# A change to a kernel

A Trainium2 kernel in Tile for eight cores. Each change is traced through the code before it is run; then its result is given, and at the end why.

## The inputs

From the reference program:

~~~python
kernel_name = 'mk_conv_preact_d1_conv_nchw512_d28a3c'
_drawn_inputs = setup_float32
def setup_float32(seed: int = 0):
    np.random.seed(seed)
    _w = jnp.asarray
    def _rec_inputs():
        import jax
        import jax.numpy as jnp
        _gk = jax.random.key(0)
        x = -0.0002928 + 1 * jax.random.normal(jax.random.fold_in(_gk, 1), (4, 512, 64, 32), jnp.float32)
        return x
    x = _rec_inputs()
    def _L0_conv_setup():
        import jax, jax.numpy as jnp
        import numpy as np
        HEADS = 8
        EPS = 1e-05
        def _layernorm(x, gamma, beta):
            mu = jnp.mean(x, axis=-1, keepdims=True)
            var = jnp.var(x, axis=-1, keepdims=True)
            return (x - mu) * jax.lax.rsqrt(var + EPS) * gamma + beta
        key = jax.random.key(0)
        ks = jax.random.split(key, 4)
        dim = 512
        x = jax.random.normal(ks[0], (4, dim, 64, 32), dtype=jnp.float32)
        w_qkv = jax.random.normal(ks[1], (dim, 3 * dim), dtype=jnp.float32) * dim ** (-0.5)
        b_qkv = jnp.zeros((3 * dim,), jnp.float32)
        w_out = jax.random.normal(ks[2], (dim, dim), dtype=jnp.float32) * dim ** (-0.5)
        b_out = jnp.zeros((dim,), jnp.float32)
        gamma1 = jnp.ones((dim,), jnp.float32)
        beta1 = jnp.zeros((dim,), jnp.float32)
        gamma2 = jnp.ones((dim,), jnp.float32)
        beta2 = jnp.zeros((dim,), jnp.float32)
        return {'x': x, 'w_qkv': w_qkv, 'b_qkv': b_qkv, 'w_out': w_out, 'b_out': b_out, 'gamma1': gamma1, 'beta1': beta1, 'gamma2': gamma2, 'beta2': beta2}
    _L0_conv_all = _L0_conv_setup()
    _L0_conv_in = {k: v for k, v in _L0_conv_all.items() if k in ('w_qkv', 'b_qkv', 'w_out', 'b_out', 'gamma1', 'beta1', 'gamma2', 'beta2', )}
    del _L0_conv_all
    return {
        "x": x,
        "L0_conv_w_qkv": _L0_conv_in["w_qkv"],
        "L0_conv_b_qkv": _L0_conv_in["b_qkv"],
        "L0_conv_w_out": _L0_conv_in["w_out"],
        "L0_conv_b_out": _L0_conv_in["b_out"],
        "L0_conv_gamma1": _L0_conv_in["gamma1"],
        "L0_conv_beta1": _L0_conv_in["beta1"],
        "L0_conv_gamma2": _L0_conv_in["gamma2"],
        "L0_conv_beta2": _L0_conv_in["beta2"],
    }
def setup_float32(seed=0):
    import zlib
    import numpy as np
    out = dict(_drawn_inputs(seed))
    spreads = {'L0_conv_b_qkv': (0.0, 0.1),
     'L0_conv_b_out': (0.0, 0.1),
     'L0_conv_gamma1': (1.0, 0.2),
     'L0_conv_beta1': (0.0, 0.1),
     'L0_conv_gamma2': (1.0, 0.2),
     'L0_conv_beta2': (0.0, 0.1)}
    factors = {}
    for name, (base, spread) in spreads.items():
        noise = np.random.default_rng([zlib.crc32(name.encode()), seed]).standard_normal(out[name].shape)
        drawn = base * np.exp(spread * noise) if base else spread * noise
        out[name] = jnp.asarray(drawn.astype(out[name].dtype))
    for name, factor in factors.items():
        out[name] = (out[name] * factor).astype(out[name].dtype)
    return out
def setup_inputs():
    return {k: jnp.asarray(v).astype(jnp.bfloat16) for k, v in setup_float32(0).items()}
~~~

## The kernel

This version passes the check below. Lines that stand in the diff are not repeated here, as marked.

~~~python
from concourse import bass, mybir
from concourse.masks import make_identity
from concourse.replica_groups import get_cc_xor_peer_info
F32 = mybir.dt.float32
BF16 = mybir.dt.bfloat16
ACT = mybir.ActivationFunctionType
OP = mybir.AluOpType
ENG = mybir.EngineType
# ... lines 9 to 20 stand in the diff
    return {"x": (("core_a", "core_b"), None, "hbm", None)}
def kernel(tc, ins, outs):
    nc = tc.nc
    out = outs[0]
    x_d = ins["x"][0].rearrange("c f t -> c (f t)")
    out_d = out.rearrange("b (t p) f w -> b p t (f w)", p=128)
# ... lines 27 to 54 stand in the diff
        stat_r = cp.tile([128, CT, 2], F32, name="stat_r")
# ... lines 56 to 67 stand in the diff
                for arm in tc.SwitchCoreId([ENG.Pool], n=128):
                    peer = get_cc_xor_peer_info(arm.logical, 1)
                    n = peer.peer_dma_mask.bit_count()
# ... lines 71 to 88 stand in the diff
                                    pattern=[[-16, 8], [0, 16]], channel_multiplier=1)
            nc.gpsimd.affine_select(out=gmat[:], in_=gmat[:], compare_op=OP.is_ge, fill=0.0, base=15,
# ... lines 91 to 314 stand in the diff
~~~

## The check

Each version is built for the chip and then run in the instruction-level simulator with its race detector on. The run must end, and the outputs must be finite and agree with the reference within bounds. A version can fail by a data race, a semaphore race, a deadlock, NaN or inf, wrong values, a read of memory that it has not written, or a refusal by the build. The simulator fills memory that was never written with NaN and refuses most reads of bytes that still belong to an earlier tile. Tile gives a tile its slot at its first write; tiles of one tag take their slots in the order in which the code first writes them, while other ready work may be reordered; a deadlock over slots is found when the kernel is built.

## Change 1, to the kernel above

~~~diff
--- before.py
+++ after.py
@@ -9,12 +9,13 @@
 C = 512
 CT = 4
 TOK = 1024
-H = 8
 DH = 64
 NP = 4
 KT = 8
-QC = 256
-NQC = 4
+NL = 4
+LW = TOK // NL
+CHUNKS = [(0, 256), (256, 256), (512, 256), (768, 128), (896, 128)]
+NC_ = len(CHUNKS)
 GROUPS = [list(range(8))]
 SCALE = DH ** -0.5
 def input_shard_spec():
@@ -27,28 +28,28 @@
     with (
         tc.tile_pool(name="const", bufs=1) as cp,
         tc.tile_pool(name="work", bufs=2) as wp,
-        tc.tile_pool(name="pt", bufs=5) as ptp,
+        tc.tile_pool(name="pt", bufs=12) as ptp,
         tc.tile_pool(name="sc", bufs=3, space=bass.MemoryType.PSUM) as scp,
         tc.tile_pool(name="acc", bufs=1, space=bass.MemoryType.PSUM) as accp,
         tc.tile_pool(name="tmp", bufs=1, space=bass.MemoryType.PSUM) as tmpp,
     ):
         x_sb = cp.tile([128, CT, TOK], BF16, name="x_sb")
         xh = cp.tile([128, CT, TOK], BF16, name="xh")
-        res = cp.tile([128, CT, TOK], BF16, name="res")
+        res = x_sb
         wraw = cp.tile([128, CT, 3 * C], BF16, name="wraw")
         wg = cp.tile([128, CT, 3 * C], BF16, name="wg")
         woraw = cp.tile([128, CT, C], BF16, name="woraw")
-        wo = wraw[:, :, 0:C]
+        wo = cp.tile([128, CT, C], BF16, name="wo")
         vecs = cp.tile([28, 128], BF16, name="vecs")
         vt = cp.tile([128, 28], F32, name="vt")
         vtb = cp.tile([128, 28], BF16, name="vtb")
         bvb = cp.tile([128, C], BF16, name="bvb")
         vbias = cp.tile([128, C], BF16, name="vbias")
-        b1bc = cp.tile([128, CT, 128], BF16, name="b1bc")
         qb = cp.tile([128, NP], F32, name="qb")
         cvec = cp.tile([128, CT], F32, name="cvec")
         ident = cp.tile([128, 128], BF16, name="ident")
-        ones = cp.tile([128, 128], BF16, name="ones")
+        ones = cp.tile([128, 512], BF16, name="ones")
+        onec = cp.tile([128, 128], BF16, name="onec")
         gmat = cp.tile([128, 128], F32, name="gmat")
         eps = cp.tile([128, 1], F32, name="eps")
         stat = cp.tile([128, CT, 2], F32, name="stat")
@@ -56,12 +57,13 @@
         ks = [[cp.tile([128, TOK], BF16, name=f"k{s}_{p}") for p in range(NP)] for s in "or"]
         vs = [[cp.tile([128, KT, 2, DH + 1], BF16, name=f"v{s}_{p}") for p in range(NP)] for s in "or"]
         qs = [cp.tile([128, TOK], BF16, name=f"q_{p}") for p in range(NP)]
-        fin = [cp.tile([128, CT, QC], BF16, name=f"fin{i}") for i in range(NQC)]
-        allf = [cp.tile([128, 8, CT, QC], BF16, name=f"allf{i}") for i in range(NQC)]
+        o_sb = [cp.tile([128, w // 128, C], BF16, name=f"osb{i}") for i, (_, w) in enumerate(CHUNKS)]
+        fin = [cp.tile([128, CT, w], BF16, name=f"fin{i}") for i, (_, w) in enumerate(CHUNKS)]
+        allf = [cp.tile([128, 7, CT, w], BF16, name=f"allf{i}") for i, (_, w) in enumerate(CHUNKS)]
         shared = [stat_r[:]] + [t[:] for t in ks[1]] + [t[:] for t in vs[1]] + [t[:] for t in allf]
         nc.scalar.preload_act_table_set("natural_log_exp_and_others")
-        with tc.collective(replica_groups=GROUPS, sems=1 + 2 * NP + NQC, shared_outs=shared) as cc:
-            s_stat, *rest = cc.sems
+        with tc.collective(replica_groups=GROUPS, sems=2 + 2 * NP + NC_, shared_outs=shared) as cc:
+            s_stat, s_k0b, *rest = cc.sems
             s_k, s_v, s_o = rest[:NP], rest[NP:2 * NP], rest[2 * NP:]
             def to_sibling(dst, src, sem):
                 n = 0
@@ -71,18 +73,37 @@
                     cc.remote_dma(dst, src, remote_sem=sem, pid=peer.peer_pid,
                                   routing_id=peer.peer_routing_id, dma_engine_mask=peer.peer_dma_mask)
                 cc.wait_inc(sem, n, acquire=[dst])
-            for t in range(CT):
-                nc.sync.dma_start(out=x_sb[:, t, :], in_=x_d[128 * t:128 * (t + 1), :])
-            for i, n in enumerate(("gamma1", "beta1", "gamma2", "beta2", "b_out")):
+            def to_rank0(ci):
+                q0, w = CHUNKS[ci]
+                for arm in tc.SwitchCoreId([ENG.Pool, ENG.SP], n=128):
+                    r = arm.logical % 8
+                    base = arm.logical - r
+                    if r:
+                        peer = get_cc_xor_peer_info(arm.logical, r)
+                        cc.remote_dma(allf[ci][:, r - 1], fin[ci][:], remote_sem=s_o[ci], pid=peer.peer_pid,
+                                      routing_id=peer.peer_routing_id, dma_engine_mask=peer.peer_dma_mask)
+                    else:
+                        n = sum(get_cc_xor_peer_info(base + i, i).peer_dma_mask.bit_count() for i in range(1, 8))
+                        nc.sync.dma_start(out=out_d[0, :, :, q0:q0 + w], in_=fin[ci][:])
+                        cc.wait_inc(s_o[ci], n, acquire=[allf[ci][:]])
+                        for i in range(1, 8):
+                            off = TOK * (i % 2) + q0
+                            nc.sync.dma_start(out=out_d[i // 2, :, :, off:off + w], in_=allf[ci][:, i - 1])
+            for eng, t in ((nc.sync, 0), (nc.scalar, 3), (nc.sync, 1), (nc.scalar, 2)):
+                eng.dma_start(out=x_sb[:, t, :], in_=x_d[128 * t:128 * (t + 1), :])
+            wq_d = ins["L0_conv_w_qkv"].rearrange("(t p) f -> p t f", p=128)
+            for i, n in ((0, "gamma1"), (1, "beta1")):
                 nc.scalar.dma_start(out=vecs[4 * i:4 * i + 4, :], in_=ins["L0_conv_" + n].rearrange("(t p) -> t p", p=128))
             nc.scalar.dma_start(out=vecs[20:24, :], in_=ins["L0_conv_b_qkv"][0:C].rearrange("(t p) -> t p", p=128))
-            nc.vector.memset(ones[:], 1.0)
-            nc.vector.memset(eps[:], 1e-5)
-            wq_d = ins["L0_conv_w_qkv"].rearrange("(t p) f -> p t f", p=128)
             for j in (1, 0, 2):
                 nc.sync.dma_start(out=wraw[:, :, C * j:C * (j + 1)], in_=wq_d[:, :, C * j:C * (j + 1)])
+            for i, n in ((2, "gamma2"), (3, "beta2"), (4, "b_out")):
+                nc.sync.dma_start(out=vecs[4 * i:4 * i + 4, :], in_=ins["L0_conv_" + n].rearrange("(t p) -> t p", p=128))
+            nc.sync.dma_start(out=bvb[:], in_=ins["L0_conv_b_qkv"][2 * C:3 * C].unsqueeze(0).partition_broadcast(128))
             nc.sync.dma_start(out=woraw[:], in_=ins["L0_conv_w_out"].rearrange("(t p) f -> p t f", p=128))
-            nc.sync.dma_start(out=bvb[:], in_=ins["L0_conv_b_qkv"][2 * C:3 * C].unsqueeze(0).partition_broadcast(128))
+            nc.vector.memset(ones[:], 1.0)
+            nc.vector.memset(onec[:], 1.0 / C)
+            nc.vector.memset(eps[:], 1e-5)
             make_identity(nc, ident[:])
             nc.gpsimd.memset(gmat[:], 1.0 / 32.0)
             nc.gpsimd.affine_select(out=gmat[:], in_=gmat[:], compare_op=OP.is_ge, fill=0.0, base=0,
@@ -91,224 +112,303 @@
                                     pattern=[[16, 8], [0, 16]], channel_multiplier=-1)
             for p in range(NP):
                 nc.gpsimd.memset(vs[0][p][:, :, :, DH:DH + 1], 1.0)
-            pv = tmpp.tile([128, 28], BF16, name="tmp")
-            nc.tensor.transpose(pv[:, 0:24], vecs[0:24, :], ident[0:24, 0:24])
-            nc.vector.tensor_copy(vtb[:, 0:24], pv[:, 0:24])
-            nc.vector.tensor_copy(vt[:, 0:24], vtb[:, 0:24])
             gam1, bet1, gam2, bet2, bo, bq = (vt[:, 4 * i:4 * i + 4] for i in range(6))
             bet1b, bet2b = vtb[:, 4:8], vtb[:, 12:16]
-            for t in range(CT):
-                bs = wp.tile([128, 2, 6], F32, name="bs", bufs=4)
-                for j in range(2):
-                    nc.vector.bn_stats(bs[:, j, :], x_sb[:, t, 512 * j:512 * (j + 1)])
-                nc.vector.bn_aggr(stat[:, t, :], bs[:])
-            msq = wp.tile([128, CT], F32, name="msq")
-            nc.vector.tensor_tensor(msq[:], stat[:, :, 0], stat[:, :, 0], OP.mult)
-            nc.vector.tensor_tensor(stat[:, :, 1], stat[:, :, 1], msq[:], OP.add)
-            to_sibling(stat_r[:], stat[:], s_stat)
-            ssum = wp.tile([128, CT, 2], F32, name="ssum")
-            nc.vector.tensor_tensor(ssum[:], stat[:], stat_r[:], OP.add)
-            gp = tmpp.tile([128, CT, 2], F32, name="tmp")
-            nc.tensor.matmul(gp[:].rearrange("p a b -> p (a b)"), gmat[:], ssum[:].rearrange("p a b -> p (a b)"), start=True, stop=True)
-            gs = wp.tile([128, CT, 2], F32, name="gs")
-            nc.vector.tensor_copy(gs[:], gp[:])
-            gv = wp.tile([128, CT], F32, name="gv")
-            nc.vector.tensor_tensor(gv[:], gs[:, :, 0], gs[:, :, 0], OP.mult)
-            nc.vector.tensor_tensor(gv[:], gs[:, :, 1], gv[:], OP.subtract)
-            ga = cp.tile([128, CT], F32, name="ga")
-            gd = cp.tile([128, CT], F32, name="gd")
-            nc.scalar.activation(ga[:], gv[:], ACT.Ln, bias=eps[:])
-            nc.scalar.activation(ga[:], ga[:], ACT.Exp, scale=-0.5)
-            nc.vector.scalar_tensor_tensor(gd[:], gs[:, :, 0], -1.0, ga[:], OP.mult, OP.mult)
-            for j in (1, 0):
+            def tmp_ps(shape=(128, 512), dt=F32):
+                return tmpp.tile(list(shape), dt, name="tmp")
+            def scale_w(j, p0, p1, eng):
                 for t in range(CT):
-                    nc.gpsimd.tensor_scalar(wg[:, t, C * j:C * (j + 1)], wraw[:, t, C * j:C * (j + 1)], gam1[:, t:t + 1], None, OP.mult)
-            for t in range(CT):
-                nc.scalar.activation(wg[:, t, 2 * C:3 * C], wraw[:, t, 2 * C:3 * C], ACT.Copy, scale=gam1[:, t:t + 1])
-            for t in range(CT):
-                nc.scalar.activation(b1bc[:, t, :], ones[:], ACT.Copy, scale=bet1[:, t:t + 1])
-            bp = scp.tile([128, 1024], F32, name="sc")
-            for m in range(NP):
-                for t in range(CT):
-                    nc.tensor.matmul(bp[:, m:m + 1], wraw[:, t, 128 * m:128 * (m + 1)], bet1b[:, t:t + 1], start=t == 0, stop=t == CT - 1)
-            for t in range(CT):
-                nc.tensor.matmul(bp[:, 512:1024], b1bc[:, t, :], wraw[:, t, 2 * C:3 * C], start=t == 0, stop=t == CT - 1)
-            nc.vector.tensor_tensor(qb[:], bp[:, 0:NP], bq, OP.add)
-            nc.vector.tensor_tensor(vbias[:], bp[:, 512:1024], bvb[:], OP.add)
-            for j in range(2):
-                cs = slice(512 * j, 512 * (j + 1))
-                gt = wp.tile([128, CT, 512], BF16, name="gt", bufs=1)
-                for t in range(CT):
-                    nc.vector.tensor_scalar(gt[:, t, :], x_sb[:, t, cs], ga[:, t:t + 1], gd[:, t:t + 1], OP.mult, OP.add)
-                st = scp.tile([128, 1024], F32, name="sc")
-                for t in range(CT):
-                    g2 = wp.tile([128, 512], BF16, name="g2", bufs=2)
-                    nc.vector.tensor_tensor(g2[:], gt[:, t, :], gt[:, t, :], OP.mult)
-                    nc.tensor.matmul(st[:, 0:512], ones[:], gt[:, t, :], start=t == 0, stop=t == CT - 1)
-                    nc.tensor.matmul(st[:, 512:1024], ones[:], g2[:], start=t == 0, stop=t == CT - 1)
-                mu = wp.tile([128, 512], BF16, name="mu")
-                m2 = wp.tile([128, 512], F32, name="m2", bufs=1)
-                rr = wp.tile([128, 512], BF16, name="rr")
-                nc.scalar.activation(mu[:], st[:, 0:512], ACT.Copy, scale=1.0 / C)
-                nc.scalar.activation(m2[:], st[:, 0:512], ACT.Square, scale=1.0 / C)
-                nc.vector.scalar_tensor_tensor(m2[:], st[:, 512:1024], 1.0 / C, m2[:], OP.mult, OP.subtract)
-                nc.scalar.activation(m2[:], m2[:], ACT.Ln, bias=eps[:])
-                nc.scalar.activation(rr[:], m2[:], ACT.Exp, scale=-0.5)
-                for t in range(CT):
-                    xc = wp.tile([128, 512], BF16, name="xc", bufs=2)
-                    nc.vector.tensor_tensor(xc[:], gt[:, t, :], mu[:], OP.subtract)
-                    nc.vector.tensor_tensor(xh[:, t, cs], xc[:], rr[:], OP.mult)
-            def k_piece(p, j, ps):
-                for t in range(CT):
-                    nc.tensor.matmul(ps, wg[:, t, C + 128 * p:C + 128 * (p + 1)], xh[:, t, 512 * j:512 * (j + 1)], start=t == 0, stop=t == CT - 1)
-                nc.vector.tensor_copy(ks[0][p][:, 512 * j:512 * (j + 1)], ps)
-                if j == 1:
-                    to_sibling(ks[1][p][:], ks[0][p][:], s_k[p])
-            def q_piece(p, j, ps):
-                for t in range(CT):
-                    nc.tensor.matmul(ps, wg[:, t, 128 * p:128 * (p + 1)], xh[:, t, 512 * j:512 * (j + 1)], start=t == 0, stop=t == CT - 1)
-                nc.vector.tensor_scalar(qs[p][:, 512 * j:512 * (j + 1)], ps, qb[:, p:p + 1], None, OP.add)
-            def v_piece(p, j, ps):
-                for i in range(4):
-                    tt = 4 * j + i
-                    for t in range(CT):
-                        nc.tensor.matmul(ps[:, 128 * i:128 * (i + 1)], xh[:, t, 128 * tt:128 * (tt + 1)],
-                                         wg[:, t, 2 * C + 128 * p:2 * C + 128 * (p + 1)], start=t == 0, stop=t == CT - 1)
-                psv = ps.rearrange("p (i d) -> p i d", i=4)
-                for hh in range(2):
-                    vb = vbias[:, 128 * p + 64 * hh:128 * p + 64 * hh + 64].unsqueeze(1).to_broadcast([128, 4, 64])
-                    nc.vector.tensor_tensor(vs[0][p][:, 4 * j:4 * j + 4, hh, 0:DH], psv[:, :, 64 * hh:64 * hh + 64], vb, OP.add)
-                if j == 1:
-                    to_sibling(vs[1][p][:], vs[0][p][:], s_v[p])
-            def tmp_ps():
-                return tmpp.tile([128, 512], F32, name="tmp")[:]
-            s0 = scp.tile([128, 1024], F32, name="sc")
-            k_piece(0, 0, s0[:, 0:512])
-            q_piece(0, 0, s0[:, 512:1024])
-            s1 = scp.tile([128, 1024], F32, name="sc")
-            k_piece(0, 1, s1[:, 0:512])
-            v_piece(0, 0, s1[:, 512:1024])
-            v_piece(0, 1, tmp_ps())
-            o_sb = {}
-            def finish_chunk(qc):
-                osb = o_sb[qc]
-                on = wp.tile([128, 2, C], BF16, name="on")
-                onT = wp.tile([128, CT, QC], BF16, name="onT")
-                def ln2():
-                    mv = wp.tile([128, 2, 2], F32, name="mv")
+                    cs = slice(C * j + 128 * p0, C * j + 128 * p1)
+                    if eng is nc.scalar:
+                        nc.scalar.activation(wg[:, t, cs], wraw[:, t, cs], ACT.Copy, scale=gam1[:, t:t + 1])
+                    else:
+                        eng.tensor_scalar(wg[:, t, cs], wraw[:, t, cs], gam1[:, t:t + 1], None, OP.mult)
+            def warm(n):
+                ps = tmp_ps()
+                for _ in range(n):
+                    nc.tensor.matmul(ps[:], ones[:, 0:128], ones[:], start=True, stop=True)
+            with tc.manual_schedule(engines={ENG.PE, ENG.Activation}):
+                for t in range(3):
+                    bs = wp.tile([128, 2, 6], F32, name="bs", bufs=3)
+                    for j in range(2):
+                        nc.vector.bn_stats(bs[:, j, :], x_sb[:, t, 512 * j:512 * (j + 1)])
+                    nc.vector.bn_aggr(stat[:, t, :], bs[:])
+                junk = wp.tile([128, TOK], BF16, name="junk", bufs=1)
+                nc.scalar.activation(junk[:], x_sb[:, 3, :], ACT.Copy, scale=1.0 / TOK, accum_out=stat[:, 3, 0:1])
+                nc.scalar.activation(junk[:], x_sb[:, 3, :], ACT.Square, scale=1.0 / 32.0, accum_out=stat[:, 3, 1:2])
+                msq = wp.tile([128, 3], F32, name="msq", bufs=1)
+                nc.vector.tensor_tensor(msq[:], stat[:, 0:3, 0], stat[:, 0:3, 0], OP.mult)
+                nc.vector.tensor_tensor(stat[:, 0:3, 1], stat[:, 0:3, 1], msq[:], OP.add)
+                to_sibling(stat_r[:], stat[:], s_stat)
+                def put_vecs(a, b):
+                    pv = tmp_ps((128, 28), BF16)
+                    nc.tensor.transpose(pv[:, 0:b], vecs[0:b, :], ident[0:b, 0:b])
+                    nc.vector.tensor_copy(vtb[:, a:b], pv[:, a:b])
+                    nc.vector.tensor_copy(vt[:, a:b], vtb[:, a:b])
+                pv8 = tmp_ps((128, 28), BF16)
+                nc.tensor.transpose(pv8[:, 0:8], vecs[0:8, :], ident[0:8, 0:8])
+                nc.vector.tensor_copy(vtb[:, 0:8], pv8[:, 0:8])
+                nc.vector.tensor_copy(vt[:, 0:8], vtb[:, 0:8])
+                warm(8)
+                scale_w(1, 0, 1, nc.scalar)
+                scale_w(0, 0, 1, nc.scalar)
+                warm(8)
+                ssum = wp.tile([128, CT, 2], F32, name="ssum", bufs=1)
+                nc.vector.tensor_tensor(ssum[:], stat[:], stat_r[:], OP.add)
+                gp = tmp_ps((128, CT, 2))
+                nc.tensor.matmul(gp[:].rearrange("p a b -> p (a b)"), gmat[:], ssum[:].rearrange("p a b -> p (a b)"), start=True, stop=True)
+                gs = wp.tile([128, CT, 2], F32, name="gs", bufs=1)
+                nc.vector.tensor_copy(gs[:], gp[:])
+                gv = wp.tile([128, CT], F32, name="gv", bufs=1)
+                nc.vector.tensor_tensor(gv[:], gs[:, :, 0], gs[:, :, 0], OP.mult)
+                nc.vector.tensor_tensor(gv[:], gs[:, :, 1], gv[:], OP.subtract)
+                ga = cp.tile([128, CT], F32, name="ga")
+                gd = cp.tile([128, CT], F32, name="gd")
+                nc.scalar.activation(ga[:], gv[:], ACT.Ln, bias=eps[:])
+                nc.scalar.activation(ga[:], ga[:], ACT.Exp, scale=-0.5)
+                nc.vector.scalar_tensor_tensor(gd[:], gs[:, :, 0], -1.0, ga[:], OP.mult, OP.mult)
+                warm(6)
+                ln = {}
+                def ln_sums(j):
+                    cs = slice(LW * j, LW * (j + 1))
+                    gt = wp.tile([128, CT, LW], BF16, name="gt")
+                    g2 = wp.tile([128, CT, LW], BF16, name="g2")
+                    for t in range(CT):
+                        nc.vector.tensor_scalar(gt[:, t, :], x_sb[:, t, cs], ga[:, t:t + 1], gd[:, t:t + 1], OP.mult, OP.add)
+                        nc.scalar.activation(g2[:, t, :], x_sb[:, t, cs], ACT.Square, scale=ga[:, t:t + 1], bias=gd[:, t:t + 1])
+                    st = tmp_ps((128, 2, LW))
+                    for t in range(CT):
+                        nc.tensor.matmul(st[:, 0, :], onec[:], gt[:, t, :], start=t == 0, stop=t == CT - 1)
+                    for t in range(CT):
+                        nc.tensor.matmul(st[:, 1, :], onec[:], g2[:, t, :], start=t == 0, stop=t == CT - 1)
+                    mu = wp.tile([128, LW], BF16, name="mu")
+                    m2 = wp.tile([128, LW], F32, name="m2")
+                    rr = wp.tile([128, LW], BF16, name="rr")
+                    nc.scalar.activation(m2[:], st[:, 0, :], ACT.Square)
+                    nc.vector.tensor_copy(mu[:], st[:, 0, :])
+                    nc.vector.tensor_tensor(m2[:], st[:, 1, :], m2[:], OP.subtract)
+                    nc.scalar.activation(m2[:], m2[:], ACT.Ln, bias=eps[:])
+                    nc.scalar.activation(rr[:], m2[:], ACT.Exp, scale=-0.5)
+                    xc = wp.tile([128, CT, LW], BF16, name="xc")
+                    for t in range(CT):
+                        nc.vector.tensor_tensor(xc[:, t, :], gt[:, t, :], mu[:], OP.subtract)
+                    ln[j] = (xc, rr)
+                def kq0(j):
+                    xc, rr = ln[j]
+                    cs = slice(LW * j, LW * (j + 1))
+                    ps = scp.tile([128, 1024], F32, name="sc")
+                    for i, off in ((0, C), (1, 0)):
+                        for t in range(CT):
+                            nc.tensor.matmul(ps[:, 512 * i:512 * i + LW], wg[:, t, off:off + 128], xc[:, t, :], start=t == 0, stop=t == CT - 1)
+                    nc.vector.tensor_tensor(ks[0][0][:, cs], ps[:, 0:LW], rr[:], OP.mult)
+                    nc.vector.tensor_tensor(qs[0][:, cs], ps[:, 512:512 + LW], rr[:], OP.mult)
+                    nc.vector.tensor_scalar(qs[0][:, cs], qs[0][:, cs], qb[:, 0:1], None, OP.add)
+                    for t in range(CT):
+                        nc.vector.tensor_tensor(xh[:, t, cs], xc[:, t, :], rr[:], OP.mult)
+                    if j % 2 == 1:
+                        h = slice(512 * (j // 2), 512 * (j // 2) + 512)
+                        to_sibling(ks[1][0][:, h], ks[0][0][:, h], s_k[0] if j == 1 else s_k0b)
+                def k_piece(p, j):
+                    cs = slice(LW * j, LW * (j + 1))
+                    ps = tmp_ps((128, LW))
+                    for t in range(CT):
+                        nc.tensor.matmul(ps[:], wg[:, t, C + 128 * p:C + 128 * (p + 1)], xh[:, t, cs], start=t == 0, stop=t == CT - 1)
+                    nc.vector.tensor_copy(ks[0][p][:, cs], ps[:])
+                    if j == NL - 1:
+                        to_sibling(ks[1][p][:], ks[0][p][:], s_k[p])
+                def q_piece(p, j):
+                    cs = slice(LW * j, LW * (j + 1))
+                    ps = tmp_ps((128, LW))
+                    for t in range(CT):
+                        nc.tensor.matmul(ps[:], wg[:, t, 128 * p:128 * (p + 1)], xh[:, t, cs], start=t == 0, stop=t == CT - 1)
+                    nc.vector.tensor_scalar(qs[p][:, cs], ps[:], qb[:, p:p + 1], None, OP.add)
+                def v_piece(p, j):
+                    ps = tmp_ps((128, 2, 2, DH))
                     for i in range(2):
-                        bs = wp.tile([128, 6], F32, name="bs2", bufs=4)
-                        nc.vector.bn_stats(bs[:], osb[:, i, :])
-                        nc.vector.bn_aggr(mv[:, i, :], bs[:])
-                    rs = wp.tile([128, 2], F32, name="rs")
-                    nc.scalar.activation(rs[:], mv[:, :, 1], ACT.Ln, bias=eps[:])
-                    nc.scalar.activation(rs[:], rs[:], ACT.Exp, scale=-0.5)
+                        tt = 2 * j + i
+                        for t in range(CT):
+                            nc.tensor.matmul(ps[:, i].rearrange("p h d -> p (h d)"), xh[:, t, 128 * tt:128 * (tt + 1)],
+                                             wg[:, t, 2 * C + 128 * p:2 * C + 128 * (p + 1)], start=t == 0, stop=t == CT - 1)
                     for i in range(2):
-                        nc.vector.tensor_scalar(on[:, i, :], osb[:, i, :], mv[:, i, 0:1], rs[:, i:i + 1], OP.subtract, OP.mult)
-                def tr():
-                    tp = tmpp.tile([128, CT, QC], BF16, name="tmp")
-                    for i in range(2):
+                        nc.vector.tensor_tensor(vs[0][p][:, 2 * j + i, :, 0:DH], ps[:, i],
+                                                vbias[:, 128 * p:128 * (p + 1)].rearrange("p (h d) -> p h d", h=2), OP.add)
+                    if j == NL - 1:
+                        to_sibling(vs[1][p][:], vs[0][p][:], s_v[p])
+                def nunits(c):
+                    return 16 * CHUNKS[c][1] // 512
+                accs = {}
+                pts = {}
+                def tiles_of(c, u):
+                    n = 512 // CHUNKS[c][1]
+                    s, k0 = divmod(n * u, KT)
+                    return s, range(k0, k0 + n)
+                def qk(n):
+                    c, p, u = n
+                    q0, w = CHUNKS[c]
+                    s, kts = tiles_of(c, u)
+                    ps = scp.tile([128, 1024], F32, name="sc")
+                    for i, kt in enumerate(kts):
+                        for hh in range(2):
+                            rows = slice(64 * hh, 64 * hh + 64)
+                            nc.tensor.matmul(ps[:, 512 * hh + w * i:512 * hh + w * (i + 1)], ks[s][p][rows, 128 * kt:128 * (kt + 1)],
+                                             qs[p][rows, q0:q0 + w], start=True, stop=True)
+                    pt = ptp.tile([128, 2, 512], BF16, name="pt")
+                    nc.scalar.activation(pt[:].rearrange("p h k -> p (h k)"), ps[:], ACT.Exp, scale=SCALE)
+                    pts[n] = pt
+                def pv_(n):
+                    c, p, u = n
+                    q0, w = CHUNKS[c]
+                    nq = w // 128
+                    s, kts = tiles_of(c, u)
+                    last = nunits(c) - 1
+                    if u == 0:
+                        accs[c, p] = accp.tile([128, nq, 2, DH + 1], F32, name="acc")
+                    acc, pt = accs[c, p], pts.pop(n)
+                    for i, kt in enumerate(kts):
+                        for hh in range(2):
+                            for qt in range(nq):
+                                nc.tensor.matmul(acc[:, qt, hh, :], pt[:, hh, w * i + 128 * qt:w * i + 128 * (qt + 1)],
+                                                 vs[s][p][:, kt, hh, :], start=u == 0 and i == 0 and hh == 0 and qt == 0,
+                                                 stop=u == last and i == len(kts) - 1, skip_group_check=True)
+                    if u == last:
+                        rz = wp.tile([128, nq, 2, 1], F32, name="rz")
+                        nc.vector.reciprocal(rz[:], acc[:, :, :, DH:DH + 1])
+                        nc.vector.tensor_tensor(
+                            o_sb[c][:, :, 128 * p:128 * (p + 1)].rearrange("p q (h d) -> p q h d", h=2),
+                            acc[:, :, :, 0:DH], rz[:].to_broadcast([128, nq, 2, DH]), OP.mult)
+                def finish_chunk(c):
+                    q0, w = CHUNKS[c]
+                    nq = w // 128
+                    osb = o_sb[c]
+                    on = wp.tile([128, nq, C], BF16, name="on")
+                    onT = wp.tile([128, CT, w], BF16, name="onT")
+                    mv = wp.tile([128, nq, 2], F32, name="mv")
+                    rs = wp.tile([128, nq], F32, name="rs")
+                    def stats():
+                        for i in range(nq):
+                            bs = wp.tile([128, 6], F32, name="bs2", bufs=4)
+                            nc.vector.bn_stats(bs[:], osb[:, i, :])
+                            nc.vector.bn_aggr(mv[:, i, :], bs[:])
+                    def norm():
+                        nc.scalar.activation(rs[:], mv[:, :, 1], ACT.Ln, bias=eps[:])
+                        nc.scalar.activation(rs[:], rs[:], ACT.Exp, scale=-0.5)
+                        for i in range(nq):
+                            nc.vector.tensor_scalar(on[:, i, :], osb[:, i, :], mv[:, i, 0:1], rs[:, i:i + 1], OP.subtract, OP.mult)
+                    def tr():
+                        tp = tmp_ps((128, CT, w), BF16)
+                        for i in range(nq):
+                            for t in range(CT):
+                                nc.tensor.transpose(tp[:, t, 128 * i:128 * (i + 1)], on[:, i, 128 * t:128 * (t + 1)], ident[:])
+                        nc.vector.tensor_copy(onT[:], tp[:])
+                    def proj(ct0, n):
+                        ps = tmp_ps((128, n, w))
+                        for i in range(n):
+                            for t in range(CT):
+                                nc.tensor.matmul(ps[:, i, :], wo[:, t, 128 * (ct0 + i):128 * (ct0 + i + 1)], onT[:, t, :], start=t == 0, stop=t == CT - 1)
+                        nc.vector.tensor_tensor(fin[c][:, ct0:ct0 + n, :], ps[:], res[:, ct0:ct0 + n, q0:q0 + w], OP.add)
+                        if ct0 + n == CT:
+                            to_rank0(c)
+                    n = 1 if w == 256 else 2
+                    return [stats, norm, tr] + [lambda ct=ct: proj(ct, n) for ct in range(0, CT, n)]
+                def prep_wo():
+                    for t in range(CT):
+                        nc.vector.tensor_scalar(wo[:, t, :], woraw[:, t, :], gam2[:, t:t + 1], None, OP.mult)
+                    ps = tmp_ps((128, CT))
+                    for m in range(CT):
                         for t in range(CT):
-                            nc.tensor.transpose(tp[:, t, 128 * i:128 * (i + 1)], on[:, i, 128 * t:128 * (t + 1)], ident[:])
-                    nc.vector.tensor_copy(onT[:], tp[:])
-                def proj(half):
-                    ps = tmpp.tile([128, 2, QC], F32, name="tmp")
-                    for i in range(2):
-                        ct = 2 * half + i
+                            nc.tensor.matmul(ps[:, m:m + 1], woraw[:, t, 128 * m:128 * (m + 1)], bet2b[:, t:t + 1], start=t == 0, stop=t == CT - 1)
+                    nc.vector.tensor_tensor(cvec[:], ps[:], bo, OP.add)
+                    nc.vector.tensor_tensor(cvec[:], cvec[:], bet1, OP.add)
+                def prep_res(t):
+                    xg = wp.tile([128, TOK], BF16, name="xg")
+                    nc.vector.tensor_scalar(xg[:], xh[:, t, :], gam1[:, t:t + 1], cvec[:, t:t + 1], OP.mult, OP.add)
+                    nc.vector.tensor_tensor(res[:, t, :], xg[:], x_sb[:, t, :], OP.add)
+                def prep_vecs():
+                    put_vecs(8, 24)
+                def prep_bias():
+                    ps = tmp_ps((128, NP))
+                    for m in range(NP):
                         for t in range(CT):
-                            nc.tensor.matmul(ps[:, i, :], wo[:, t, 128 * ct:128 * (ct + 1)], onT[:, t, :], start=t == 0, stop=t == CT - 1)
-                    nc.vector.tensor_tensor(fin[qc][:, 2 * half:2 * half + 2, :], ps[:], res[:, 2 * half:2 * half + 2, QC * qc:QC * (qc + 1)], OP.add)
-                    if half == 1:
-                        inc = cc.remote_dma_broadcast_einops(
-                            allf[qc][:].rearrange("p r t q -> p r (t q)"), fin[qc][:].rearrange("p t q -> p (t q)"), remote_sem=s_o[qc], repeat="R p f -> S p R f")
-                        cc.wait_inc(s_o[qc], inc, acquire=[allf[qc][:]])
-                        for r in range(8):
-                            off = TOK * (r % 2) + QC * qc
-                            nc.sync.dma_start(out=out_d[r // 2, :, :, off:off + QC], in_=allf[qc][:, r])
-                return [ln2, tr, lambda: proj(0), lambda: proj(1)]
-            def prep_out():
-                for t in range(CT):
-                    nc.gpsimd.tensor_scalar(wo[:, t, :], woraw[:, t, :], gam2[:, t:t + 1], None, OP.mult)
-                ps = tmpp.tile([128, CT], F32, name="tmp")
-                for m in range(CT):
-                    for t in range(CT):
-                        nc.tensor.matmul(ps[:, m:m + 1], woraw[:, t, 128 * m:128 * (m + 1)], bet2b[:, t:t + 1], start=t == 0, stop=t == CT - 1)
-                nc.vector.tensor_tensor(cvec[:], ps[:], bo, OP.add)
-                nc.vector.tensor_tensor(cvec[:], cvec[:], bet1, OP.add)
-                for t in range(CT):
-                    nc.gpsimd.tensor_scalar(res[:, t, :], xh[:, t, :], gam1[:, t:t + 1], cvec[:, t:t + 1], OP.mult, OP.add)
-                for t in range(CT):
-                    nc.gpsimd.tensor_tensor(res[:, t, :], res[:, t, :], x_sb[:, t, :], OP.add)
-            blocks = [(qc, p) for p in range(NP) for qc in (0, 1)] + [(2, p) for p in range(NP)] + [(3, p) for p in range(NP)]
-            units = [(b, u) for b in range(len(blocks)) for u in range(KT)]
-            fill = {}
-            for p in range(1, NP):
-                b = 8 * (p - 1)
-                for i, f in enumerate((lambda p=p: k_piece(p, 0, tmp_ps()), lambda p=p: k_piece(p, 1, tmp_ps()),
-                                       lambda p=p: v_piece(p, 0, tmp_ps()), lambda p=p: v_piece(p, 1, tmp_ps()),
-                                       lambda p=p: q_piece(p, 0, tmp_ps()))):
-                    fill.setdefault(b + 1 + i, []).append(f)
-            fill.setdefault(23, []).append(prep_out)
-            for p in range(NP):
-                fill.setdefault(25 + p, []).append(lambda p=p: q_piece(p, 1, tmp_ps()))
-            def schedule_finish(qc, j):
-                for i, f in enumerate(finish_chunk(qc)):
-                    fill.setdefault(j + i, []).append(f)
-            accs = {}
-            pts = {}
-            def qk(n):
-                b, u = units[n]
-                qc, p = blocks[b]
-                s = 0 if u < 4 else 1
-                kt0 = 2 * (u % 4)
-                ps = scp.tile([128, 1024], F32, name="sc")
-                for i in range(2):
-                    for hh in range(2):
-                        rows = slice(64 * hh, 64 * hh + 64)
-                        nc.tensor.matmul(ps[:, 512 * hh + 256 * i:512 * hh + 256 * i + 256],
-                                         ks[s][p][rows, 128 * (kt0 + i):128 * (kt0 + i + 1)],
-                                         qs[p][rows, QC * qc:QC * (qc + 1)], start=True, stop=True)
-                pt = ptp.tile([128, 2, 2, QC], BF16, name="pt")
-                nc.scalar.activation(pt[:].rearrange("p h k q -> p (h k q)"), ps[:], ACT.Exp, scale=SCALE)
-                pts[n] = pt
-            def pv_(n):
-                b, u = units[n]
-                qc, p = blocks[b]
-                s = 0 if u < 4 else 1
-                kt0 = 2 * (u % 4)
-                if u == 0:
-                    accs[b] = accp.tile([128, 2, 2, DH + 1], F32, name="acc")
-                acc, pt = accs[b], pts.pop(n)
-                for i in range(2):
-                    for hh in range(2):
-                        for qt in range(2):
-                            nc.tensor.matmul(acc[:, qt, hh, :], pt[:, hh, i, 128 * qt:128 * (qt + 1)],
-                                             vs[s][p][:, kt0 + i, hh, :],
-                                             start=u == 0 and i == 0 and hh == 0 and qt == 0,
-                                             stop=u == KT - 1 and i == 1, skip_group_check=True)
-                if u == KT - 1:
-                    if p == 0:
-                        o_sb[qc] = wp.tile([128, 2, C], BF16, name="osb", bufs=3)
-                    rz = wp.tile([128, 2, 2, 1], F32, name="rz")
-                    nc.vector.reciprocal(rz[:], acc[:, :, :, DH:DH + 1])
-                    nc.vector.tensor_tensor(
-                        o_sb[qc][:, :, 128 * p:128 * (p + 1)].rearrange("p q (h d) -> p q h d", h=2),
-                        acc[:, :, :, 0:DH], rz[:].to_broadcast([128, 2, 2, DH]), OP.mult)
-            nb = len(units) // 2
-            with tc.manual_schedule(engines={ENG.PE}):
-                for j in range(nb + 1):
-                    if j < nb:
-                        qk(2 * j)
-                        qk(2 * j + 1)
-                    for f in fill.pop(j, []):
+                            nc.tensor.matmul(ps[:, m:m + 1], wraw[:, t, 128 * m:128 * (m + 1)], bet1b[:, t:t + 1], start=t == 0, stop=t == CT - 1)
+                    nc.vector.tensor_tensor(qb[:], ps[:], bq, OP.add)
+                def prep_vbias():
+                    ps = tmp_ps()
+                    for t in range(CT):
+                        nc.tensor.matmul(ps[:], bet1b[:, t:t + 1].to_broadcast([128, 128]), wraw[:, t, 2 * C:3 * C], start=t == 0, stop=t == CT - 1)
+                    nc.vector.tensor_tensor(vbias[:], ps[:], bvb[:], OP.add)
+                prep_vecs()
+                prep_bias()
+                ln_sums(0)
+                kq0(0)
+                ln_sums(1)
+                qk((0, 0, 0))
+                scale_w(2, 0, 1, nc.scalar)
+                kq0(1)
+                prep_vbias()
+                qk((0, 0, 1))
+                ln_sums(2)
+                qk((1, 0, 0))
+                qk((1, 0, 1))
+                kq0(2)
+                v_piece(0, 0)
+                v_piece(0, 1)
+                qk((0, 0, 2))
+                ln_sums(3)
+                qk((1, 0, 2))
+                qk((2, 0, 0))
+                kq0(3)
+                v_piece(0, 2)
+                v_piece(0, 3)
+                qk((2, 0, 1))
+                qk((2, 0, 2))
+                head = [(0, 0, 0), (0, 0, 1), (1, 0, 0), (1, 0, 1), (0, 0, 2), (1, 0, 2), (2, 0, 0), (2, 0, 1), (2, 0, 2)]
+                order = [(0, 0, 3), (1, 0, 3), (2, 0, 3)] + [(c, 0, u) for c in range(NC_) for u in range(nunits(c))
+                                                            if not (c < 3 and u < 4)]
+                order += [(c, p, u) for p in range(1, NP) for c in range(NC_) for u in range(nunits(c))]
+                pv_order = [(c, p, u) for p in range(NP) for c in range(NC_) for u in range(nunits(c))]
+                nb = (len(order) + 1) // 2
+                done = set(head)
+                fill = {}
+                def put(j, f):
+                    while j in fill:
+                        j += 1
+                    fill[j] = f
+                    return j
+                for j in (2, 1, 0):
+                    pass
+                pos = 0
+                put(1, lambda: [scale_w(j, 1, NP, nc.vector) for j in (1, 2, 0)])
+                for p in range(1, NP):
+                    b = (p - 1) * 16
+                    start = 2 if p == 1 else b - 2
+                    step = (14.0 if p == 1 else 16.0) / 12
+                    seq = [lambda i=i, p=p: k_piece(p, i) for i in range(NL)]
+                    seq += [lambda i=i, p=p: v_piece(p, i) for i in range(NL)]
+                    seq += [lambda i=i, p=p: q_piece(p, i) for i in range(NL)]
+                    for i, f in enumerate(seq):
+                        put(int(start + step * i), f)
+                extra = [prep_wo] + [lambda t=t: prep_res(t) for t in range(CT)]
+                for i, f in enumerate(extra):
+                    put(28 + i, f)
+                k = 0
+                for j in range(nb + 40):
+                    if k == len(pv_order) and j >= nb and not fill:
+                        break
+                    avail = set(done)
+                    for n in order[2 * j:2 * j + 2]:
+                        qk(n)
+                        done.add(n)
+                    f = fill.pop(j, None)
+                    if f:
                         f()
-                    if j > 0:
-                        for n in (2 * j - 2, 2 * j - 1):
-                            pv_(n)
-                            b, u = units[n]
-                            qc, p = blocks[b]
-                            if u == KT - 1 and p == NP - 1:
-                                schedule_finish(qc, j + 1)
-                for j in sorted(fill):
-                    for f in fill[j]:
-                        f()
+                    lag = len(done) - k
+                    m = 3 if (lag > 5 and not f) else 2
+                    for _ in range(m):
+                        if k < len(pv_order) and pv_order[k] in (avail if j < nb else done):
+                            c, p, u = pv_order[k]
+                            pv_(pv_order[k])
+                            k += 1
+                            if p == NP - 1 and u == nunits(c) - 1:
+                                jj = j
+                                for g in finish_chunk(c):
+                                    jj = put(jj + 1, g)
~~~

### Trace

1. The diff in order.
- Constants: `LW` = 256, `CHUNKS` of widths 256, 256, 256, 128, 128, `NC_` = 5.
- Pools: `pt` goes from 5 to 12 slots. `res` becomes `x_sb`; `wo` gets its own tile; `b1bc` goes; `ones` widens; `onec` is new.
- `o_sb`, `fin`, `allf` are per chunk; `allf` has 7 peer slices.
- Semaphores: `2 + 2 * NP + NC_` = 15, with `s_k0b` added.
- `to_rank0` replaces the broadcast; loads are reordered.
- Statistics: channel tile 3 moves to ScalarE accumulators.
- Layer norm: four slices of 256, with pair 0's K and Q made inside it.
- Attention: `head`, `order`, `pv_order`, and a `fill` of one function per slot.
- PE and Activation both run in written order.

2. Semaphores. `s_stat, s_k0b, *rest` leaves 13: four for K, four for V, five for the output. Pair 0's K uses `s_k[0]` at `j == 1` and `s_k0b` at `j == 3`, so its halves do not share a count. Pairs 1 to 3 send once at `j == NL - 1`. No shared increment is visible for the statistics, K and V.

3. PSUM. `sc` is 4096 bytes, two banks, times 3 = 6; `acc` and `tmp` take one each, 8 in all. The largest `tmp` is `(128, 2, LW)` in F32 = 2048 bytes, and `(128, CT, w)` in BF16 at w = 256 is also 2048. In `st` the second group's `start` comes after the first group's last matmul. The Trainium skill's PSUM page says `first_mm` clears bits, not data, so the finished sums stay. This closes.

4. Statistics. `Square` with `scale=1.0 / 32.0` accumulates x²/1024, and `Copy` with `1.0 / TOK` gives the mean. Tiles 0 to 2 turn variance into E[x²] by adding `msq`. `gmat` at 1/32 averages 16 channels over two cores. Consistent.

5. Early operands. `gam1` and `bet1` come from `pv8`, rows 0 to 8. `put_vecs(8, 24)` then fills rows 8 to 24 before `prep_bias`, which reads `bq`. `scale_w(1, 0, 1, nc.scalar)` and `scale_w(0, 0, 1, nc.scalar)` precede `kq0(0)`. `scale_w(2, 0, 1, nc.scalar)` and `prep_vbias` precede `v_piece(0, 0)`. Each has its writer first.

6. Head units. `qk((0, 0, 0))` needs queries 0–255 and keys 0–255, written by `kq0(0)`. `qk((0, 0, 1))` and `qk((1, 0, 1))` need keys up to 511 and queries up to 511: `kq0(1)`. `qk((0, 0, 2))`, `qk((1, 0, 2))` and `qk((2, 0, 0))` need up to token 767: `kq0(2)`. (2, 0, 1) and (2, 0, 2) follow `kq0(3)`. All in order.

7. Do twelve `pt` slots suffice?
- The head leaves 9 live.
- j = 0 makes 11, then three PV units leave 8.
- j = 1 makes 10; only (0,0,3) is in `avail`, leaving 9.
- j = 2 makes 11, leaving 10.
- j = 3 makes 12, leaving 10; j = 4 and 5 repeat that.
- j = 8 has no filler, so three are consumed.
The peak is 12, which fits; no slot cycle follows here.

8. Fillers for pair 1, by hand. `put(1, ...)` takes slot 1. For p = 1, `start` = 2 and `step` = 14/12. The K pieces take 2, 3, 4, 5; the V pieces take int(6.67) = 6, 7, 9, 10. `q_piece(1, 0)` is i = 8: int(2 + 9.33) = 11. The other Q pieces take 12, 13, 14. No earlier entry occupies slot 11, so `put` does not move it.

9. When does pair 1 first read its Q? Pair 0 has 8 + 8 + 8 + 4 + 4 = 32 units. `head` has 9, so `order` holds 23 for pair 0: three with u = 3, twelve for chunks 0 to 2 with u ≥ 4, and eight for chunks 3 and 4. Thus `order[22]` is (4, 0, 3) and `order[23]` is (0, 1, 0). Trip j = 11 takes `order[22:24]`.

10. Order inside trip 11. The loop body is `for n in order[2 * j:2 * j + 2]: qk(n)`, and only afterwards `f = fill.pop(j, None)` and `f()`. So `qk((0, 1, 0))` is written before `q_piece(1, 0)`. It reads `qs[p][rows, q0:q0 + w]`, that is `qs[1][0:64, 0:256]` and `qs[1][64:128, 0:256]`. The only writer of `qs[1]` is `nc.vector.tensor_scalar(qs[p][:, cs], ...)` in `q_piece`; `kq0` writes only `qs[0]`. Could the scheduler put the writer first? PE is under `tc.manual_schedule`, and dependencies follow the order of tracing, which makes the later write wait for this read. The read therefore meets a tile with no first write and no slot of its own. This holds on every core and every schedule.

11. Later pairs. Pair 2 begins at index 55, j = 27. Its list starts at 14, where slot 14 is taken, so the early pieces shift to 15, 16, 17; `q_piece(2, 0)` lands at 24. Pair 3 begins at index 87, j = 43; its Q starts near 40. Both come in time. The slip is confined to pair 1, whose second chunk starts at index 31, j = 15, after slot 14.

12. SBUF space, per partition and padded to 32 bytes. The old version:
- const: 53,248 + 4,768 + 114,944 = 172,960
- `pt`: 10,240
- work: 29,504
- total: 212,704
That is just under 208 KiB (212,992).
The new version:
- const: 49,152 + 4,768 + 114,944 = 168,864
- `pt`: 24,576
- work: 31,360
- total: 224,800
The Trainium skill's SBUF page gives 224 KiB active and about 208 KiB usable after the DMA descriptor scratch. The new total is below the first (229,376) and 11,808 bytes above the second. If the full scratch is reserved in this build, allocation also fails. That is a real rival, but it depends on the reservation, which no printed line sets.

13. `to_rank0`. Rank r sends to rank 0 into slice r − 1, and rank 0 counts the seven masks before reading. Only rank 0 writes `out_d`; which cores' outputs the check compares is not printed, so nothing is concluded. `res = x_sb` is updated in place after the last layer-norm read and before the first projection; it closes.

14. Weighing. The certain fault is in step 10: `qk((0, 1, 0))` reads `qs[1]` in trip 11 ahead of its first write, and it shows itself as soon as that read is tracked. The space excess of step 12 is second, as it rests on the usable limit. NaN would be only a consequence if the unwritten read were let through. The forecast is a read of memory that was never written.

Verdict before the run: it reads memory that it has not written, or goes out of bounds (chance of passing: 3 in 100).

### Result

The version was refused by the build.

~~~text
ValueError: Not enough space for pool "pt" with 24 kb per partition, max_allocated=0 in MemoryType.SB. There was 12.3125 kb per partition left
Pool allocated at kernel.py:38
~~~

## Trying a fix

Step 12 found the space excess: pool "pt" needs 24 kb, 12.3125 kb is left, so 11.6875 kb is missing. Putting `junk`, `xg`, `on` and `onT` under `gt`, `g2` and `xc` frees 14 kb. Step 10's late `q_piece(1, 0)` is mended too, by a shorter `step`.

~~~diff
--- before.py
+++ after.py
@@ -134,5 +134,5 @@
                         nc.vector.bn_stats(bs[:, j, :], x_sb[:, t, 512 * j:512 * (j + 1)])
                     nc.vector.bn_aggr(stat[:, t, :], bs[:])
-                junk = wp.tile([128, TOK], BF16, name="junk", bufs=1)
+                junk = wp.tile([128, TOK], BF16, name="gt")
                 nc.scalar.activation(junk[:], x_sb[:, 3, :], ACT.Copy, scale=1.0 / TOK, accum_out=stat[:, 3, 0:1])
                 nc.scalar.activation(junk[:], x_sb[:, 3, :], ACT.Square, scale=1.0 / 32.0, accum_out=stat[:, 3, 1:2])
@@ -281,6 +281,6 @@
                     nq = w // 128
                     osb = o_sb[c]
-                    on = wp.tile([128, nq, C], BF16, name="on")
-                    onT = wp.tile([128, CT, w], BF16, name="onT")
+                    on = wp.tile([128, nq, C], BF16, name="g2")
+                    onT = wp.tile([128, CT, w], BF16, name="xc")
                     mv = wp.tile([128, nq, 2], F32, name="mv")
                     rs = wp.tile([128, nq], F32, name="rs")
@@ -321,5 +321,5 @@
                     nc.vector.tensor_tensor(cvec[:], cvec[:], bet1, OP.add)
                 def prep_res(t):
-                    xg = wp.tile([128, TOK], BF16, name="xg")
+                    xg = wp.tile([128, TOK], BF16, name="gt")
                     nc.vector.tensor_scalar(xg[:], xh[:, t, :], gam1[:, t:t + 1], cvec[:, t:t + 1], OP.mult, OP.add)
                     nc.vector.tensor_tensor(res[:, t, :], xg[:], x_sb[:, t, :], OP.add)
@@ -382,5 +382,5 @@
                     b = (p - 1) * 16
                     start = 2 if p == 1 else b - 2
-                    step = (14.0 if p == 1 else 16.0) / 12
+                    step = (13.0 if p == 1 else 16.0) / 12
                     seq = [lambda i=i, p=p: k_piece(p, i) for i in range(NL)]
                     seq += [lambda i=i, p=p: v_piece(p, i) for i in range(NL)]
~~~

26.3125 kb should be left for the 24 kb pool. The shared tags hold tiles of at most 2048 bytes whose uses follow one another in code order. Pair 1's pieces fill slots 2 to 13, with `q_piece(1, 0)` at 10, before trip 11. Slot 8 is now taken, yet the peak stays at 12 `pt` tiles. The untested risks are the free choice of slots and the output written only by rank 0. Chance of passing: 66 in 100.

The patched version passed the check.

The run passes, so the freed 14 kb makes "pt" fit with all twelve slots, and the patch cures the refusal. Nothing was run on a chip. The shorter `step` was not tested alone, so the run does not prove that hunk; by the code it puts `q_piece(1, 0)` ahead of its reader. Given up are the separate slots of `junk`, `xg`, `on` and `onT`, which may now wait for earlier tiles, and the empty slot 8.

## Why change 1 failed

The deciding rule is the limit on space. The Trainium skill's SBUF page gives 224 KiB per partition less the DMA scratch, and all SBUF pools open at the same time have to fit in that together at their full `bufs`, whatever the order of the instructions. Before the change the total was 212,704 bytes by step 12's sums, only about 130 below the limit, with five `pt` slots; `wo` was a view of `wraw`. The seven further `pt` slots add 14,336 bytes, which alone is more than that margin.

Step 10's fault is one of order: a tile has to be written, in the order of the code, before its first read. Before the change `q_piece(p, 0, tmp_ps())` stood in the slots of `fill` ahead of its pair's first `qk`. No run showed this fault.

On a chip. The build refuses this version, so no program exists and nothing reaches a chip.

The trace in hindsight. Step 12 had the right sums to within 160 bytes, then set them aside: "it depends on the reservation, which no printed line sets". Step 14 ranked them second. The skill page states the reserve and about 208 KiB usable, and the passing version's total, just below that figure, gave no reason to expect more room. The new total of 224,800 therefore pointed to a refusal.

Step 14 also expected the unwritten read to show itself first. The message shows that pool space stopped the build; no instruction ran.

Step 7's peak of twelve `pt` tiles explains the slot count but says nothing of their bytes.

To carry over. When a change raises a pool's `bufs` or adds tiles, total the SBUF bytes per partition against the roughly 208 KiB that the skill page leaves usable on trn2. An excess there that is larger than the error of the sums ranks as a build refusal, ahead of faults in the instruction order.
